# A change to a kernel

A Trainium2 kernel in raw Bass. Each change is traced through the code before it is run; then its result is given, and at the end why.

## The inputs

From the reference program:

~~~python
kernel_name = 'mk_macaron_d1_jaxref_r4_a7f883'
_drawn_inputs = setup_inputs
def setup_inputs(seed: int=0):
    np.random.seed(seed)
    _w = jnp.asarray
    def _L0_attn_setup():
        import jax, jax.numpy as jnp
        import numpy as np
        HEADS = 16
        EPS = 1e-08
        def _attention(x, Wq, Wkv, Wo, heads=HEADS, causal=True, eps=EPS):
            B, N, D = x.shape
            dh = D // heads
            q = x @ Wq.T
            k, v = jnp.split(x @ Wkv.T, 2, axis=-1)
            def split_heads(t):
                return t.reshape(B, N, heads, dh).transpose(0, 2, 1, 3)
            q, k, v = map(split_heads, (q, k, v))
            q = q * dh ** (-0.5)
            sim = jnp.einsum('bhid,bhjd->bhij', q, k)
            mask_value = -jnp.finfo(sim.dtype).max
            if causal:
                causal_mask = jnp.triu(jnp.ones((N, N), dtype=bool), 1)
                sim = jnp.where(causal_mask, mask_value, sim)
            m = jax.lax.stop_gradient(jnp.max(sim, axis=-1, keepdims=True))
            e = jnp.exp(sim - m)
            num = jnp.einsum('bhij,bhjd->bhid', e, v)
            den = jnp.sum(e, axis=-1, keepdims=True) + eps
            out = num / den
            out = out.transpose(0, 2, 1, 3).reshape(B, N, D)
            return out @ Wo.T
        key = jax.random.key(seed)
        k0, k1, k2, k3 = jax.random.split(key, 4)
        B, N, D = (2, 512, 256)
        x = jax.random.normal(k0, (B, N, D), jnp.float32)
        Wq = jax.random.normal(k1, (D, D), jnp.float32) * 0.02
        Wkv = jax.random.normal(k2, (2 * D, D), jnp.float32) * 0.02
        Wo = jax.random.normal(k3, (D, D), jnp.float32) * 0.02
        return {'x': x, 'Wq': Wq, 'Wkv': Wkv, 'Wo': Wo}
    _L0_attn_in = _L0_attn_setup()
    def _L0_ffn_setup():
        import jax, jax.numpy as jnp
        import numpy as np
        H = 256
        E = 8
        B, S = (4, 512)
        key = jax.random.key(seed)
        k1, k2, k3, k4 = jax.random.split(key, 4)
        x = jax.random.normal(k1, (B, S, H), dtype=jnp.float32)
        wg = jax.random.normal(k2, (H, E), dtype=jnp.float32) * 0.02
        W = jax.random.normal(k3, (E, H, H), dtype=jnp.float32) * 0.02
        b = jax.random.normal(k4, (E, H), dtype=jnp.float32) * 0.02
        return {'x': x, 'wg': wg, 'W': W, 'b': b}
    _L0_ffn_in = _L0_ffn_setup()
    _d = {'L0_attn_x': _L0_attn_in['x'], 'L0_attn_Wq': _L0_attn_in['Wq'], 'L0_attn_Wkv': _L0_attn_in['Wkv'], 'L0_attn_Wo': _L0_attn_in['Wo'], 'L0_ffn_wg': _L0_ffn_in['wg'], 'L0_ffn_W': _L0_ffn_in['W'], 'L0_ffn_b': _L0_ffn_in['b']}
    _x0 = _d['L0_attn_x']
    _d['L0_attn_x'] = jax.random.normal(jax.random.fold_in(jax.random.key(seed), 1), (2, 2048, 256), dtype=_x0.dtype)
    del _x0
    return _d
def setup_inputs(seed=0):
    import zlib
    import numpy as np
    out = dict(_drawn_inputs(seed))
    spreads = {}
    factors = {'L0_attn_Wq': 8.0, 'L0_attn_Wkv': 8.0, 'L0_attn_Wo': 8.0, 'L0_ffn_b': 8.0}
    for name, (base, spread) in spreads.items():
        noise = np.random.default_rng([zlib.crc32(name.encode()), seed]).standard_normal(out[name].shape)
        drawn = base * np.exp(spread * noise) if base else spread * noise
        out[name] = jnp.asarray(drawn.astype(out[name].dtype))
    for name, factor in factors.items():
        out[name] = (out[name] * factor).astype(out[name].dtype)
    return out
~~~

## The kernel

This version passes the check below. Parts that the changes do not touch are left out, as marked.

~~~python
from contextlib import ExitStack
import concourse.bass as bass
from concourse import mybir
P = 128
BATCH, SEQ, D = 2, 2048, 256
HEADS, EXPERTS = 16, 8
DH = D // HEADS
TOKENS = BATCH * SEQ
TILES = TOKENS // P
CAP = TOKENS // EXPERTS
KC = D // P
BT = 4
BLOCK = BT * P
BLOCKS = TOKENS // BLOCK
LN_EPS = 1e-5
DEN_EPS = 1e-8
SCALE = DH ** -0.5
NEG = -3.0e38
GH = 4
GROUPS = BATCH * HEADS // GH
GF = GH * DH
PARTS = 3
ROWS = 6 * DH
AROWS = ROWS + PARTS
WIN = 512
# ... lines 26 to 29 left out
ERING = 4
CHUNKS = [(t, h, c, min(WIN, (t + 1) * P - c * WIN))
          for t in range(QT) for h in range(GH) for c in range(t // BT + 1)]
NC_ = len(CHUNKS)
EARLY_T = 12
EARLY_CHUNKS = sum(1 for c in CHUNKS if c[0] < EARLY_T)
# ... lines 36 to 41 stand in the diff
ACT = mybir.ActivationFunctionType
AX = mybir.AxisListType
F32 = mybir.dt.float32
BF16 = mybir.dt.bfloat16
I32 = mybir.dt.int32
ds = bass.ds
class Core:
    pass
def sems(nc, stack, *names):
    return [stack.enter_context(nc.semaphore(n)) for n in names]
def in_pairs(eng, count, body):
    for s in range(2):
        body(0, s)
    with eng.Fori(1, count // 2) as k:
        for s in range(2):
            body(k, s)
def wait_free(eng, sem, value):
    if not isinstance(value, int) or value:
        eng.wait_ge(sem, value)
# ... lines 61 to 89 stand in the diff
        def _(pool):
            nc.gpsimd.memset(m.ident_f[:, :], 0.0).then_inc(made, 1)
            nc.gpsimd.memset(m.ident_b[:, :], 0.0).then_inc(made, 1)
            nc.gpsimd.memset(m.before[:, :], 1.0).then_inc(made, 1)
            nc.gpsimd.memset(m.maskneg[:, :], 0.0).then_inc(made, 1)
            pool.wait_ge(made, 4)
            nc.gpsimd.affine_select(out=m.ident_f[:, :], in_=m.ident_f[:, :], compare_op=ALU.not_equal, fill=1.0,
                                    base=0, pattern=[[-1, P]], channel_multiplier=1).then_inc(made, 1)
            nc.gpsimd.affine_select(out=m.ident_b[:, :], in_=m.ident_b[:, :], compare_op=ALU.not_equal, fill=1.0,
                                    base=0, pattern=[[-1, P]], channel_multiplier=1).then_inc(made, 1)
            nc.gpsimd.affine_select(out=m.before[:, :], in_=m.before[:, :], compare_op=ALU.is_gt, fill=0.0,
                                    base=0, pattern=[[1, P]], channel_multiplier=-1).then_inc(made, 1)
            nc.gpsimd.affine_select(out=m.maskneg[:, :], in_=m.maskneg[:, :], compare_op=ALU.is_ge, fill=NEG,
                                    base=WIN - P, pattern=[[-1, WIN]], channel_multiplier=1).then_inc(made, 1)
            for e in range(EXPERTS):
                nc.gpsimd.memset(m.rank[:, :, e:e + 1], float(EXPERTS - e)).then_inc(made, 1)
class Moments:
    def __init__(self, nc, stack, tag, m, rounds):
        def sb(name, shape):
            return stack.enter_context(nc.sbuf_tensor(f"{tag}_{name}", shape, F32))
# ... lines 110 to 113 left out
        self.st_done, self.sum_done, self.step, self.var_done, self.rstd_done = sems(
            nc, stack, *(f"{tag}_{n}" for n in ("st_done", "sum_done", "mo_step", "var_done", "rstd_done")))
    def vector(self, dve, r):
        nc, at = self.nc, slice(r * self.n, (r + 1) * self.n)
        a, b, c, d = (self.work[:, n, at] for n in range(4))
        for i in range(at.start, at.stop):
            nc.vector.bn_stats(self.stats[:, i, :], self.m.X[:, i, :]).then_inc(self.st_done, 1)
# ... lines 121 to 130 left out
        nc.vector.scalar_tensor_tensor(out=a, in0=c, scalar=1.0 / D, in1=d, op0=ALU.mult, op1=ALU.add)\
            .then_inc(self.step, 1)
        dve.wait_ge(self.step, 3 * r + 3)
        nc.vector.tensor_scalar(self.var_eps[:, at], a, LN_EPS, None, ALU.add).then_inc(self.var_done, 1)
    def gpsimd(self, pool, r):
        at = slice(r * self.n, (r + 1) * self.n)
        pool.wait_ge(self.var_done, r + 1)
        self.nc.gpsimd.tensor_tensor(self.rstd[:, at], self.var_eps[:, at], self.m.neghalf[:, at], ALU.pow)\
            .then_inc(self.rstd_done, 1)
# ... lines 140 to 147 stand in the diff
        def sb(name, shape, dt):
            return st.enter_context(nc.sbuf_tensor(f"{tag}_{name}", shape, dt))
        def sem(*names):
            return sems(nc, st, *(f"{tag}_{n}" for n in names))
        mo = Moments(nc, st, tag, m, ROUNDS)
        rows = sb("rows", [P, TILES, ROW], F32)
        xt = sb("xt", [P, 2, 2, KC, BLOCK], F32)
        wg = sb("wg", [P, KC, EXPERTS], F32)
        z, ez, pick, ranked, at = (sb(n, [P, ROUNDS, RT, EXPERTS], F32) for n in ("z", "ez", "pick", "ranked", "at"))
        mask = sb("mask", [P, ROUNDS, RT, EXPERTS], BF16)
        before = sb("count", [P, ROUNDS + 1, EXPERTS], F32)
        lmax, se, gate, cm, loc, keep, locc, base, slotf, drop = (
            sb(n, [P, ROUNDS, RT], F32) for n in
            ("lmax", "se", "gate", "cm", "loc", "keep", "locc", "base", "slotf", "drop"))
        slot = sb("slot", [P, TILES], I32)
# ... lines 163 to 167 left out
        ye = sb("ye", [P, 2, BT, D], F32)
        xtp = st.enter_context(nc.psum_tensor(f"{tag}_xtp", [P, 2, KC, BLOCK], F32))
        pos = st.enter_context(nc.psum_tensor(f"{tag}_pos", [P, ROUNDS, P], F32))
        yp = st.enter_context(nc.psum_tensor(f"{tag}_yp", [P, 2, 2 * D], F32))
        lgp = st.enter_context(nc.psum_tensor(f"{tag}_lg", [P, 2 * D], F32))
        lg = [lgp[:, 0:RE], yp[:, 0, 0:RE]]
        (wg_loaded, counted, numbered, xn_ready, xtp_ready, xt_ready, lg_ready, chain, z_ready, ez_ready,
         mask_ready, pos_ready, slot_ready, scattered, w_loaded, xe_in0, xe_in1, xetp_ready, xet_ready, yp_ready,
         yp_read, ye_ready, marks_ready, added0, added1, x_stored, passed) = sem(
            "wg_loaded", "counted", "numbered", "xn_ready", "xtp_ready", "xt_ready", "lg_ready", "chain", "z_ready",
            "ez_ready", "mask_ready", "pos_ready", "slot_ready", "scattered", "w_loaded", "xe_in0", "xe_in1",
            "xetp_ready", "xet_ready", "yp_ready", "yp_read", "ye_ready", "marks_ready", "added0", "added1",
            "x_stored", "passed")
        xe_in, added = (xe_in0, xe_in1), (added0, added1)
        block = st.enter_context(nc.Block())
# ... lines 183 to 190 stand in the diff
                wait_free(sp, marks_ready, k * 2)
                sp.dma_start(xe[:, s, :, :], xs[ds((k * 2 + s) * CAP, CAP), :].rearrange("(t p) d -> p t d", p=P))\
                    .then_inc(xe_in[s], 16)
            in_pairs(sp, EXPERTS, step)
        @block.vector
        def _(dve):
# ... lines 197 to 201 left out
            def normalise(r):
                dve.wait_ge(mo.rstd_done, r + 1)
                for i in range(r * RT, (r + 1) * RT):
                    mo.normalise(rows[:, i, 0:D], i).then_inc(xn_ready, 1)
            def route(r):
# ... lines 207 to 232 left out
                link(nc.vector.tensor_reduce(loc[:, r, :], pick[:, r, :, :], AX.X, ALU.add))
                link(nc.vector.tensor_scalar(keep[:, r, :], loc[:, r, :], float(CAP), None, ALU.is_lt))
                link(nc.vector.scalar_tensor_tensor(out=rows[:, tiles, D + 1], in0=gate[:, r, :], scalar=0.5,
                                                    in1=keep[:, r, :], op0=ALU.mult, op1=ALU.mult))
                link(nc.vector.tensor_tensor(slotf[:, r, :], base[:, r, :], loc[:, r, :], ALU.add))
                link(nc.vector.tensor_scalar(drop[:, r, :], keep[:, r, :], -2.0 * TOKENS, 2.0 * TOKENS,
                                             ALU.mult, ALU.add))
                nc.vector.tensor_tensor(slot[:, tiles], slotf[:, r, :], drop[:, r, :], ALU.add)\
# ... lines 241 to 250 stand in the diff
            route(ROUNDS - 1)
            dve.wait_ge(w_loaded, 32)
            def step(k, s):
                e = k * 2 + s
                dve.wait_ge(xe_in[s], k * 16 + 16)
                wait_free(dve, added[s], k * (16 * BT))
                nc.vector.tensor_copy(marks[:, s, :, :], xe[:, s, :, D:ROW]).then_inc(marks_ready, 1)
                for u in range(2):
                    dve.wait_ge(yp_ready, e * 2 + (u + 1))
                    pair = ye[:, s, 2 * u:2 * u + 2, :]
                    nc.vector.tensor_tensor(pair, yp[:, u, :].rearrange("p (t d) -> p t d", d=D),
                                            bias[:, ds(e, 1), :].to_broadcast([P, 2, D]), ALU.add).then_inc(yp_read, 1)
                    if u == 0:
                        dve.wait_ge(marks_ready, e + 1)
                    dve.wait_ge(yp_read, e * 2 + (u + 1))
                    for t in range(2 * u, 2 * u + 2):
                        nc.vector.tensor_scalar(ye[:, s, t, :], ye[:, s, t, :], marks[:, s, t, 1:2], None, ALU.mult)\
                            .then_inc(ye_ready, 1)
            in_pairs(dve, EXPERTS, step)
        @block.gpsimd
        def _(pool):
            nc.gpsimd.iota(rows[:, :, D].bitcast(I32), pattern=[[P, TILES]], base=0, channel_multiplier=1)\
                .then_inc(numbered, 1)
            pool.wait_ge(numbered, 1)
            def scatter(r):
                pool.wait_ge(slot_ready, r + 1)
                for i in range(r * RT, (r + 1) * RT):
                    nc.gpsimd.indirect_dma_start(
                        out=xs[:, :], out_offset=bass.IndirectOffsetOnAxis(ap=slot[:, i:i + 1], axis=0),
                        in_=rows[:, i, :], in_offset=None, bounds_check=TOKENS - 1,
                        oob_is_err=False).then_inc(scattered, 16)
            mo.gpsimd(pool, 0)
            mo.gpsimd(pool, 1)
# ... lines 284 to 292 stand in the diff
                    nc.gpsimd.indirect_dma_start(
                        out=target, out_offset=bass.IndirectOffsetOnAxis(ap=marks[:, s, t, 0:1].bitcast(I32), axis=0),
                        in_=ye[:, s, t, :], in_offset=None, bounds_check=TOKENS - 1, oob_is_err=False,
                        compute_op=ALU.add).then_inc(added[s], 16)
            in_pairs(pool, EXPERTS, step)
            for s in range(2):
                pool.wait_ge(added[s], EXPERTS // 2 * BT * 16)
        @block.scalar
        def _(act):
            act.dma_start(weights[:, :, :, :], io["w_t"].rearrange("e (c p) f -> p e c f", p=P)).then_inc(w_loaded, 16)
            act.dma_start(bias[:, :, :], io["b"].unsqueeze(0).to_broadcast([P, EXPERTS, D])).then_inc(w_loaded, 16)
# ... lines 304 to 306 left out
            for r in range(ROUNDS):
                for b in range(2):
                    act.wait_ge(xtp_ready, 2 * r + b + 1)
                    if r >= 2:
                        act.wait_ge(lg_ready, r - 1)
                    nc.scalar.activation(xt[:, r % 2, b, :, :], xtp[:, b, :, :], ACT.Copy).then_inc(xt_ready, 1)
# ... lines 313 to 323 stand in the diff
                for b in range(2):
                    for t in range(BT):
                        i = 2 * BT * r + b * BT + t
                        if t == 0:
                            pe.wait_ge(xn_ready, i + BT)
                            if r:
                                pe.wait_ge(xt_ready, 2 * r - 1 + b)
                        for c in range(KC):
                            last = pe.transpose(xtp[:, b, c, t * P:(t + 1) * P], rows[:, i, c * P:(c + 1) * P],
                                                m.ident_f[:, :])
                    last.then_inc(xtp_ready, 1)
                for b in range(2):
                    pe.wait_ge(xt_ready, 2 * r + b + 1)
                    for t in range(BT):
                        i = b * BT + t
                        for c in range(KC):
                            last = pe.matmul(lg[r % 2][:, i * EXPERTS:(i + 1) * EXPERTS], xt[:, r % 2, b, c, t * P:(t + 1) * P],
                                             wg[:, c, :], start=(c == 0), stop=(c == KC - 1))
                last.then_inc(lg_ready, 1)
            def count(r):
# ... lines 344 to 351 left out
                for i in range(RT):
                    last = pe.matmul(pos[:, r, RE:RE + EXPERTS], m.ones_b[:, :], mask[:, r, i, :], start=(i == 0),
                                     stop=(i == RT - 1))
                last.then_inc(pos_ready, 1)
# ... lines 356 to 361 left out
            pe.wait_ge(w_loaded, 32)
            pe.wait_ge(xt_ready, 2 * ROUNDS)
            def step(k, s):
# ... lines 365 to 367 left out
                for c in range(KC):
                    for t in range(BT):
                        last = pe.transpose(xtp[:, s, c, t * P:(t + 1) * P], xe[:, s, t, c * P:(c + 1) * P],
                                            m.ident_f[:, :])
                last.then_inc(xetp_ready, 1)
                pe.wait_ge(xet_ready, e + 1)
                for u in range(2):
                    if not isinstance(e, int) or e:
                        pe.wait_ge(yp_read, e * 2 + (u - 1))
                    for t in range(2):
                        for c in range(KC):
                            tok = (2 * u + t) * P
                            last = pe.matmul(yp[:, u, t * D:(t + 1) * D], xet[:, s, c, tok:tok + P],
                                             weights[:, ds(e, 1), c, :], start=(c == 0), stop=(c == KC - 1))
# ... lines 382 to 388 stand in the diff
        mo = Moments(nc, st, "pr", m, ROUNDS)
        ring = sb("ring", [P, 2, BT, D], F32)
        xt = sb("xt", [P, 2, KC, BLOCK], F32)
        w = sb("w", [P, 3, KC, D], F32)
        parts = sb("parts", [P, 2, 2, PARTS, KC * BLOCK], BF16)
        rest = sb("rest", [P, 2, 2, KC * BLOCK], F32)
        vals = sb("vals", [P, 2, BT, D], F32)
        xtp = st.enter_context(nc.psum_tensor("pr_xtp", [P, KC, BLOCK], F32))
        qkp = [st.enter_context(nc.psum_tensor(f"pr_{n}p", [P, KC * BLOCK], F32)) for n in "qk"]
        vp = st.enter_context(nc.psum_tensor("pr_vp", [P, BT, D], F32))
        (w_loaded, xn_ready, xtp_ready, xt_ready, v_ready, v_out, stored0, stored1, filled) = sems(
            nc, st, *(f"pr_{n}" for n in ("w_loaded", "xn_ready", "xtp_ready", "xt_ready", "v_ready", "v_out",
                                          "stored0", "stored1", "filled")))
        x_in = sems(nc, st, *(f"pr_x_in{r}" for r in range(ROUNDS)))
        qk_ready = sems(nc, st, "pr_q_ready", "pr_k_ready")
        part1 = sems(nc, st, "pr_q_part1", "pr_k_part1")
        rest1 = sems(nc, st, "pr_q_rest", "pr_k_rest")
        part2 = sems(nc, st, "pr_q_part2", "pr_k_part2")
        part3 = sems(nc, st, "pr_q_part3", "pr_k_part3")
        stored = (stored0, stored1)
        dmas = 3
        scale = (SCALE, 1.0)
# ... lines 411 to 426 stand in the diff
                    dve.wait_ge(part1[n], j + 1)
                    nc.vector.scalar_tensor_tensor(out=rest[:, s, n, :], in0=qkp[n][:, :], scalar=scale[n], in1=first,
                                                   op0=ALU.mult, op1=ALU.subtract).then_inc(rest1[n], 1)
                    dve.wait_ge(rest1[n], j + 1)
# ... lines 431 to 497 stand in the diff
                    for n in range(2):
                        sp.wait_ge(part3[n], j + 1)
                        sp.dma_start(m.QK[n][ds(j, 1), :, :].rearrange("o (x p) t -> p (o x) t", p=P),
                                     parts[:, s, n, :, :].rearrange("p a (c t) -> p (a c) t", c=KC))\
                            .then_inc(stored[s], 16)
                    sp.wait_ge(v_out, j + 1)
                    sp.dma_start(m.VALUES[ds(j * BT, BT), :, :].rearrange("t p f -> p t f"), vals[:, s, :, :])\
                        .then_inc(stored[s], 16)
            for s in range(2):
                sp.wait_ge(stored[s], BLOCKS // 2 * dmas * 16)
def attend(nc, m):
    with ExitStack() as st:
        def sb(name, shape, dt):
            return st.enter_context(nc.sbuf_tensor(f"at_{name}", shape, dt))
        def ps(name, shape, dt=F32):
            return st.enter_context(nc.psum_tensor(f"at_{name}", shape, dt))
# ... lines 514 to 526 left out
        (scores_ready, exp_done, pv_done, masked, job_ready, job_read, max_step, rows_ready, rows_stored, rows_early,
         rows_late, o_out, norm_step, v_in, v_laid, passed) = sems(nc, st, *(f"at_{n}" for n in (
             "scores_ready", "exp_done", "pv_done", "masked", "job_ready", "job_read", "max_step", "rows_ready",
             "rows_stored", "rows_early", "rows_late", "o_out", "norm_step", "v_in", "v_laid", "passed")))
        quarter = [sems(nc, st, *(f"at_in{s}_{w}" for w in range(WINS))) for s in range(2)]
        block = st.enter_context(nc.Block())
# ... lines 533 to 562 left out
        def raised(g, per, plus=0):
# ... lines 564 to 566 left out
        def per_group(g, per, plus=0):
# ... lines 568 to 587 left out
        def _(sp):
            def load(b, hg, s, earlier):
# ... lines 590 to 599 left out
                if earlier is not None:
                    sp.wait_ge(v_laid, earlier)
                sp.dma_start(v_raw[:, :, :], m.VALUES[b * QT:(b + 1) * QT, :, ds(hg * GF, GF)]
                             .rearrange("k p f -> p k f")).then_inc(v_in, 16)
            def max_rows_in(g, s, early):
# ... lines 605 to 607 left out
                if not isinstance(g, int) or g:
                    wait_alone(sp, rows_early if early else rows_late, per_group(g, 16), passed)
                wait_alone(sp, rows_ready, done, passed)
                sp.dma_start(dram.rearrange("c r x -> r c x"), max_rows[0:(w1 - w0) * GH * BT, :, :])\
                    .then_inc(rows_stored, 16)
                sp.wait_ge(rows_stored, done * 16)
                sp.dma_start(Q[s][ROWS:AROWS, w0:w1, :, :].rearrange("c w h t -> c (w h t)"),
                             dram.rearrange("c r x -> c (r x)")).then_inc(rows_early if early else rows_late, 16)
            def step(g, s, nxt, nb=None, nh=None):
                max_rows_in(g, s, False)
                if nxt:
                    max_rows_in(g + 1, 1 - s, True)
                if nb is not None:
                    sp.wait_ge(pv_done, raised(g, NU, NU))
                    load(nb, nh, s, g + 2)
# ... lines 623 to 633 left out
        def _(pool):
# ... lines 635 to 638 left out
            def step(g, s, nxt):
                for n, (w, kb) in enumerate(UNITS):
                    off = kb * P - w * WIN
                    if nxt and n == NU // 2:
                        lay_values(g + 1, 1 - s)
                    if off < 0:
                        continue
                    wait_alone(pool, exp_done, raised(g, 2 * NU, 2 * n + 2), passed)
                    tri = ex[n % ERING][:, :, off:off + P]
                    nc.gpsimd.affine_select(out=tri, in_=tri, compare_op=ALU.is_ge, fill=0.0, base=0,
                                            pattern=[[0, GH], [1, P]], channel_multiplier=-1).then_inc(masked, 1)
# ... lines 650 to 652 left out
        def _(act):
            def window_out(g, w, job):
# ... lines 655 to 657 left out
                nc.scalar.activation(osb[:, :], sums[:, :], ACT.Copy).then_inc(o_out, 1)
            def step(g, s, nxt):
                def turned(w):
                    return jobs_done(g, number_of(nxt, ("window", w - 1)) + 1)
                for n, (w, kb) in enumerate(UNITS):
                    off = max(0, kb * P - w * WIN)
                    act.wait_ge(pv_done, raised(g, NU, n - ERING + 1))
                    for half in range(2):
                        act.wait_ge(scores_ready, per_group(g, 2 * NU, 2 * n + half + 1))
                        nc.scalar.activation(ex[n % ERING][:, 2 * half:2 * half + 2, off:WIN],
                                             score[half][:, :, off:WIN], ACT.Exp).then_inc(exp_done, 1)
                    if n == 0 and not first(g):
                        window_out(g - 1, WINS - 1, jobs_done(g, number_of(True, ("window", WINS - 2)) + 1 - PER_GROUP))
                    if w > 0 and kb == 0:
                        window_out(g, w - 1, None if w == 1 and first(g) else turned(w - 1))
                if not nxt:
                    window_out(g, WINS - 1, turned(WINS - 1))
# ... lines 675 to 677 left out
        def _(dve):
# ... lines 679 to 694 left out
            def split(g, s, early, read, turned):
                r0, r1 = (0, EARLY_T * GH) if early else (EARLY_T * GH, QT * GH)
                n = r1 - r0
                done = [0]
                start = per_group(g, 2 * 5, 0 if early else 5)
                def link(ins):
                    done[0] += 1
                    ins.then_inc(max_step, 1)
                    dve.wait_ge(max_step, start + done[0])
                dve.wait_ge(job_read, read)
                link(nc.vector.tensor_reduce(neg_max[:, 0:n], part_max[s][:, r0:r1, :], AX.X, ALU.max, negate=True))
                if turned is not None:
                    dve.wait_ge(job_ready, turned)
                link(nc.vector.tensor_copy(max_parts[:, 0, 0:n], neg_max[:, 0:n]))
                link(nc.vector.tensor_tensor(left[:, 0:n], neg_max[:, 0:n], max_parts[:, 0, 0:n], ALU.subtract))
                link(nc.vector.tensor_copy(max_parts[:, 1, 0:n], left[:, 0:n]))
                link(nc.vector.tensor_tensor(max_parts[:, 2, 0:n], left[:, 0:n], max_parts[:, 1, 0:n], ALU.subtract))
# ... lines 712 to 720 left out
            def normalise(at, g, number, w):
                dve.wait_ge(job_ready, jobs_done(at, number + 1))
                start = per_group(g, 2 * WINS, 2 * w)
                view = bank[number % RING][:, :].rearrange("p (t h a f) -> p (t h) a f", t=BT, h=GH, a=2)
                nc.vector.tensor_scalar(den[:, 0, :], view[:, :, 1, 0:1].rearrange("p n f -> p (n f)"), DEN_EPS, None,
                                        ALU.add).then_inc(norm_step, 1)
                dve.wait_ge(norm_step, start + 1)
                nc.vector.reciprocal(den[:, 1, :], den[:, 0, :]).then_inc(norm_step, 1)
                dve.wait_ge(norm_step, start + 2)
                nc.vector.tensor_tensor(
                    m.AT[:, ds(g * QT + w * BT, BT), :].rearrange("p t (h d) -> p (t h) d", h=GH), view[:, :, 0, :],
                    den[:, 1, :].unsqueeze(2).to_broadcast([P, BT * GH, DH]), ALU.mult).then_inc(job_read, 1)
# ... lines 733 to 768 left out
        def _(pe):
# ... lines 770 to 780 left out
            def rows(g, number, early, split_count):
# ... lines 782 to 784 left out
                for c in range(PARTS):
                    last = pe.transpose(bank[number % RING][0:n, c * P // 2:(c + 1) * P // 2].bitcast(BF16),
                                        max_parts[:, c, 0:n], m.ident_b[:, :])
                last.then_inc(job_ready, 1)
            def window(at, g, number, w):
                free(at, number)
                pe.wait_ge(o_out, raised(g, WINS, w + 1))
                for t in range(BT):
                    last = pe.transpose(bank[number % RING][:, t * P:(t + 1) * P], osb[:, t * P:(t + 1) * P],
                                        m.ident_f[:, :])
                last.then_inc(job_ready, 1)
            def pv(g, s, n):
# ... lines 797 to 805 left out
                for h in range(GH):
                    last = pe.matmul(sums[32 * h:32 * h + 32, off:WIN], V[s][:, kb * GH + h, :],
                                     ex[n % ERING][:, h, off:WIN],
                                     start=(kb == 0), stop=(kb == (w + 1) * WIN // P - 1))
                last.then_inc(pv_done, 1)
# ... lines 811 to 813 left out
            def step(g, s, nxt, visit, next_visit):
# ... lines 815 to 828 left out
                for n, (w, kb) in enumerate(UNITS):
# ... lines 830 to 833 left out
                    for half in range(2):
                        pe.wait_ge(exp_done, raised(g, 2 * NU, 2 * n - 1 + half))
                        for h in range(2):
                            hh = 2 * half + h
                            last = pe.matmul(score[half][:, h, off:WIN], K[s][:, kb // BT, hh, kb % BT * P:(kb % BT + 1) * P],
                                             Q[s][:, w, hh, off:WIN], start=True, stop=True)
                        last.then_inc(scores_ready, 1)
# ... lines 841 to 866 left out
def output(nc, m, io):
    with ExitStack() as st:
        def sb(name, shape, dt):
            return st.enter_context(nc.sbuf_tensor(f"op_{name}", shape, dt))
        rows = sb("rows", [P, 2, BT, D], F32)
        at = sb("at", [P, 2, KC, BLOCK], F32)
        wo = sb("wo", [P, KC, D], F32)
        atp = st.enter_context(nc.psum_tensor("op_atp", [P, 2, KC, BLOCK], F32))
        yp = st.enter_context(nc.psum_tensor("op_yp", [P, 2, BT, D], F32))
        w_loaded, rows_ready, atp_ready, at_ready, y_ready, x_ready = sems(
            nc, st, *(f"op_{n}" for n in ("w_loaded", "rows_ready", "atp_ready", "at_ready", "y_ready", "x_ready")))
        half = BLOCKS // BATCH
        block = st.enter_context(nc.Block())
        @block.sync
        def _(sp):
            sp.dma_start(wo[:, :, :], io["wo_t"].rearrange("(c p) f -> p c f", p=P)).then_inc(w_loaded, 16)
        @block.scalar
        def _(act):
            def gather(j):
                b, k = divmod(j, half)
                if j >= 2:
                    act.wait_ge(atp_ready, j - 1)
                src = m.AT[:, b * GH * QT:(b + 1) * GH * QT, :].rearrange("p (g t) f -> p t g f", g=GH)
                nc.scalar.activation(rows[:, j % 2, :, :].rearrange("p t (g f) -> p t g f", g=GH),
                                     src[:, k * BT:(k + 1) * BT, :, :], ACT.Copy).then_inc(rows_ready, 1)
            gather(0)
            for j in range(BLOCKS):
                if j + 1 < BLOCKS:
                    gather(j + 1)
                act.wait_ge(atp_ready, j + 1)
                if j >= 2:
                    act.wait_ge(y_ready, j - 1)
                nc.scalar.activation(at[:, j % 2, :, :], atp[:, j % 2, :, :], ACT.Copy).then_inc(at_ready, 1)
        @block.tensor
        def _(pe):
            def turn(j):
                pe.wait_ge(rows_ready, j + 1)
                if j >= 2:
                    pe.wait_ge(at_ready, j - 1)
                for c in range(KC):
                    for t in range(BT):
                        last = pe.transpose(atp[:, j % 2, c, t * P:(t + 1) * P], rows[:, j % 2, t, c * P:(c + 1) * P],
                                            m.ident_f[:, :])
                last.then_inc(atp_ready, 1)
            turn(0)
            pe.wait_ge(w_loaded, 16)
            for j in range(BLOCKS):
# ... lines 914 to 918 left out
                for t in range(BT):
                    for c in range(KC):
                        last = pe.matmul(yp[:, j % 2, t, :], at[:, j % 2, c, t * P:(t + 1) * P], wo[:, c, :],
                                         start=(c == 0), stop=(c == KC - 1))
                last.then_inc(y_ready, 1)
        @block.vector
        def _(dve):
            for j in range(BLOCKS):
                dve.wait_ge(y_ready, j + 1)
                xb = m.X[:, j * BT:(j + 1) * BT, :]
                nc.vector.tensor_tensor(xb, yp[:, j % 2, :, :], xb, ALU.add).then_inc(x_ready, 1)
def build(nc, io):
    with ExitStack() as st:
        def sb(name, shape, dt, stack=st):
            return stack.enter_context(nc.sbuf_tensor(name, shape, dt))
        def dram(name, shape, dt):
            return nc.dram_tensor(name, shape, dt, kind="Internal").ap()
        m = Core()
        m.X = sb("X", [P, TILES, D], F32)
# ... lines 938 to 940 left out
        m.before = sb("before", [P, P], BF16)
        m.maskneg = sb("maskneg", [P, WIN], F32)
        m.neghalf = sb("neghalf", [P, TILES], F32)
        m.rank = sb("rank", [P, TILES, EXPERTS], F32)
        m.XS = [dram(f"slots{n}", (TOKENS, ROW), F32) for n in range(2)]
        m.SUM = dram("sum", (TOKENS, D), F32)
        m.QK = [dram(n, (BLOCKS, PARTS * D, BLOCK), BF16) for n in ("q_parts", "k_parts")]
# ... lines 948 to 955 stand in the diff
            m.V = [sb(f"v{s}", [P, QT * GH, 2 * DH], F32, mid) for s in range(2)]
            m.part_max = [sb(f"pm{s}", [P, QT * GH, WINS], F32, mid) for s in range(2)]
            project(nc, m, io)
# ... lines 959 to 965 stand in the diff
    from concourse.bass_utils import run_bass_kernel_spmd
    def get(name):
        return np.asarray(inputs[name])
    def by_dim(w):
        return w.T.reshape(D, HEADS // GH, GH, DH).transpose(0, 1, 3, 2).reshape(D, D)
    wkv = get("L0_attn_Wkv")
    arrays = {
        "x": get("L0_attn_x").reshape(TOKENS, D),
        "wq_t": by_dim(get("L0_attn_Wq")),
        "wk_t": by_dim(wkv[:D]),
        "wv_t": wkv[D:].T,
# ... lines 977 to 983 left out
    io = {n: nc.dram_tensor(n, a.shape, mybir.dt.from_np(a.dtype), kind="ExternalInput").ap()
          for n, a in arrays.items()}
    io["out"] = nc.dram_tensor("out", (TOKENS, D), F32, kind="ExternalOutput").ap()
# ... lines 987 to 989 left out
~~~

## The check

Each version is built for the chip and then run in the instruction-level simulator with its race detector on. The run must end, and the outputs must be finite and agree with the reference within bounds. A version can fail by a data race, a semaphore race, a deadlock, NaN or inf, wrong values, a read of memory that it has not written, or a refusal by the build. The simulator fills memory that was never written with NaN and refuses most reads of bytes that still belong to an earlier tile. The race detector takes semaphore waits and drains, with what follows from them, as order. Queue order serves between TensorE's matmuls and transposes, except in the row-tile case below; on another engine it does not order a compute instruction's write after an earlier compute instruction's read, whatever the distance. It also counts as data races, when nothing orders them, two engines on one PSUM bank and 32-partition quadrant, reads included; two matmuls from different row tiles of one tiling mode into one bank and quadrant; and two Pool instructions in which different Q7 cores both read or both write the same 16 partitions, the cores being counted from each operand's start partition. A wait on an engine's compute instruction covers its earlier compute instructions. Most reads of SBUF or PSUM bytes last written under another tensor's name are refused, padding included.

## Change 1, to the kernel above

~~~diff
--- before.py
+++ after.py
@@ -36,6 +36,7 @@
 RING = 3
 AHEAD = 20
 EARLY_JOB = EARLY_CHUNKS + 6
+ROUNDS = 4
 ROW = D + 2
 NOBODY = 1 << 24
 ALU = mybir.AluOpType
@@ -61,29 +62,28 @@
 def wait_alone(eng, sem, value, passed):
     eng.wait_ge(sem, value)
     eng.sem_inc(passed, 1)
+def fill_slots(eng, m, xs, filled):
+    per = P * (TILES // 4)
+    for k in range(4):
+        eng.dma_start(xs[k * per:(k + 1) * per, :].rearrange("(p a) d -> p (a d)", p=P),
+                      m.empty[:, :, :].rearrange("p a d -> p (a d)")).then_inc(filled, 16)
 def constants(nc, m, io):
     with ExitStack() as st:
-        empty = st.enter_context(nc.sbuf_tensor("empty", [P, TILES // 4, ROW], F32))
-        made, zeroed, stored, ones_made = sems(nc, st, "c_made", "c_zeroed", "c_stored", "c_ones")
+        made, zeroed, ones_made = sems(nc, st, "c_made", "c_zeroed", "c_ones")
         block = st.enter_context(nc.Block())
-        per = P * (TILES // 4)
+        per = TILES // ROUNDS
         @block.sync
         def _(sp):
-            sp.dma_start(m.X[:, :, :], io["x"].rearrange("(i p) d -> p i d", p=P)).then_inc(stored, 16)
+            for r in range(ROUNDS):
+                sp.dma_start(m.X[:, r * per:(r + 1) * per, :],
+                             io["x"][r * per * P:(r + 1) * per * P, :].rearrange("(i p) d -> p i d", p=P))\
+                    .then_inc(m.x_in[r], 16)
             sp.wait_ge(zeroed, 2)
-            for xs in m.XS:
-                for k in range(4):
-                    sp.dma_start(xs[k * per:(k + 1) * per, :].rearrange("(p a) d -> p (a d)", p=P),
-                                 empty[:, :, :].rearrange("p a d -> p (a d)")).then_inc(stored, 16)
-        @block.scalar
-        def _(act):
-            act.dma_start(m.SUM.rearrange("(p a) d -> p (a d)", p=P), io["x"].rearrange("(p a) d -> p (a d)", p=P))\
-                .then_inc(stored, 16)
-            act.wait_ge(stored, (2 * 4 + 2) * 16)
+            fill_slots(sp, m, m.XS[0], m.filled[0])
         @block.vector
         def _(dve):
-            nc.vector.memset(empty[:, :, 0:D], 0.0).then_inc(zeroed, 1)
-            nc.vector.memset(empty[:, :, D:ROW].bitcast(I32), NOBODY).then_inc(zeroed, 1)
+            nc.vector.memset(m.empty[:, :, 0:D], 0.0).then_inc(zeroed, 1)
+            nc.vector.memset(m.empty[:, :, D:ROW].bitcast(I32), NOBODY).then_inc(zeroed, 1)
             nc.vector.memset(m.ones_b[:, :], 1.0).then_inc(ones_made, 1)
             nc.vector.memset(m.neghalf[:, :], -0.5).then_inc(ones_made, 1)
         @block.gpsimd
@@ -140,8 +140,8 @@
     def normalise(self, out, i):
         return self.nc.vector.tensor_scalar(out, self.m.X[:, ds(i, 1), :].rearrange("p o d -> p (o d)"),
                                             self.mean[:, ds(i, 1)], self.rstd[:, ds(i, 1)], ALU.subtract, ALU.mult)
-def moe(nc, m, tag, xs, target, io, last_layer):
-    ROUNDS = 4
+def moe(nc, m, tag, layer, target, io):
+    xs = m.XS[layer]
     RT = TILES // ROUNDS
     RE = RT * EXPERTS
     with ExitStack() as st:
@@ -183,8 +183,10 @@
         @block.sync
         def _(sp):
             sp.dma_start(wg[:, :, :], io["wg"].rearrange("(c p) e -> p c e", p=P)).then_inc(wg_loaded, 16)
-            if last_layer:
-                sp.dma_start(target.rearrange("(i p) d -> p i d", p=P), m.X[:, :, :]).then_inc(x_stored, 16)
+            if layer == 0:
+                for r in range(ROUNDS):
+                    sp.wait_ge(m.x_in[r], 16)
+            sp.dma_start(target.rearrange("(i p) d -> p i d", p=P), m.X[:, :, :]).then_inc(x_stored, 16)
             sp.wait_ge(scattered, 16 * TILES)
             def step(k, s):
                 wait_free(sp, xetp_ready, k * 2)
@@ -241,10 +243,12 @@
                     .then_inc(slot_ready, 1)
             nc.vector.memset(before[:, 0, :], 0.0).then_inc(counted, 1)
             dve.wait_ge(counted, 1)
-            mo.vector(dve, 0)
             for r in range(ROUNDS):
-                if r + 1 < ROUNDS:
-                    mo.vector(dve, r + 1)
+                for ahead in ((0, 1) if r == 0 else (r + 1,)):
+                    if ahead < ROUNDS:
+                        if layer == 0:
+                            dve.wait_ge(m.x_in[ahead], 16)
+                        mo.vector(dve, ahead)
                 normalise(r)
                 if r:
                     route(r - 1)
@@ -284,9 +288,10 @@
             for r in range(ROUNDS):
                 if r + 2 < ROUNDS:
                     mo.gpsimd(pool, r + 2)
+                if r == 0:
+                    pool.wait_ge(m.filled[layer], 16 * 4)
                 scatter(r)
-            if last_layer:
-                pool.wait_ge(x_stored, 16)
+            pool.wait_ge(x_stored, 16)
             def step(k, s):
                 for t in range(BT):
                     wait_alone(pool, ye_ready, (k * 2 + s) * BT + (t + 1), passed)
@@ -313,11 +318,15 @@
                 if r:
                     exps(r - 1)
             exps(ROUNDS - 1)
+            if layer == 0:
+                fill_slots(act, m, m.XS[1], m.filled[1])
             def step(k, s):
                 act.wait_ge(xetp_ready, k * 2 + s + 1)
                 wait_free(act, yp_ready, k * 4)
                 nc.scalar.activation(xet[:, s, :, :], xtp[:, s, :, :], ACT.Copy).then_inc(xet_ready, 1)
             in_pairs(act, EXPERTS, step)
+            if layer == 0:
+                act.wait_ge(m.filled[1], 16 * 4)
         @block.tensor
         def _(pe):
             def logits(r):
@@ -382,7 +391,6 @@
                     last.then_inc(yp_ready, 1)
             in_pairs(pe, EXPERTS, step)
 def project(nc, m, io):
-    ROUNDS = 4
     with ExitStack() as st:
         def sb(name, shape, dt):
             return st.enter_context(nc.sbuf_tensor(f"pr_{name}", shape, dt))
@@ -411,16 +419,17 @@
         block = st.enter_context(nc.Block())
         @block.vector
         def _(dve):
-            for r in range(ROUNDS):
-                dve.wait_ge(x_in[r], 16)
-                mo.vector(dve, r)
-            dve.wait_ge(mo.rstd_done, ROUNDS)
-            def step(k, s):
-                j = k * 2 + s
-                wait_free(dve, xtp_ready, k * 2)
+            def normalise(j):
+                if j % 2 == 0:
+                    dve.wait_ge(mo.rstd_done, j // 2 + 1)
+                if j >= 2:
+                    dve.wait_ge(xtp_ready, j - 1)
                 for t in range(BT):
-                    mo.normalise(ring[:, s, t, :], j * BT + t).then_inc(xn_ready, 1)
-                wait_free(dve, stored[s], k * (dmas * 16))
+                    mo.normalise(ring[:, j % 2, t, :], j * BT + t).then_inc(xn_ready, 1)
+            def split(j):
+                s = j % 2
+                if j >= 2:
+                    dve.wait_ge(stored[s], j // 2 * (dmas * 16))
                 for n in range(2):
                     first, second, third = (parts[:, s, n, c, :] for c in range(PARTS))
                     dve.wait_ge(qk_ready[n], j + 1)
@@ -431,67 +440,89 @@
                     nc.vector.tensor_copy(second, rest[:, s, n, :]).then_inc(part2[n], 1)
                     dve.wait_ge(part2[n], j + 1)
                     nc.vector.tensor_tensor(third, rest[:, s, n, :], second, ALU.subtract).then_inc(part3[n], 1)
-            in_pairs(dve, BLOCKS, step)
+            for r in range(2):
+                dve.wait_ge(x_in[r], 16)
+                mo.vector(dve, r)
+            normalise(0)
+            for j in range(BLOCKS):
+                if j + 1 < BLOCKS:
+                    normalise(j + 1)
+                split(j)
+                if j % 2 == 0 and j // 2 + 2 < ROUNDS:
+                    r = j // 2 + 2
+                    dve.wait_ge(x_in[r], 16)
+                    mo.vector(dve, r)
         @block.gpsimd
         def _(pool):
+            for r in range(2):
+                mo.gpsimd(pool, r)
             for n, fill in enumerate([(m.K[s][ROWS:AROWS, :, :, :], 1.0) for s in range(2)]
                                      + [(m.V[s][:, :, DH:2 * DH], 1.0) for s in range(2)]
                                      + [(m.part_max[s][:, :, :], NEG) for s in range(2)]):
                 if n:
                     pool.wait_ge(filled, n)
                 nc.gpsimd.memset(*fill).then_inc(filled, 1)
-            for r in range(ROUNDS):
-                mo.gpsimd(pool, r)
+                if n == 3:
+                    mo.gpsimd(pool, 2)
+            mo.gpsimd(pool, 3)
         @block.scalar
         def _(act):
-            def step(k, s):
-                j = k * 2 + s
+            for n, name in enumerate(("wq_t", "wk_t", "wv_t")):
+                act.dma_start(w[:, n, :, :], io[name].rearrange("(c p) f -> p c f", p=P)).then_inc(w_loaded, 16)
+            def copy_turned(j):
                 act.wait_ge(xtp_ready, j + 1)
-                wait_free(act, v_ready, k * 2)
-                nc.scalar.activation(xt[:, s, :, :], xtp[:, :, :], ACT.Copy).then_inc(xt_ready, 1)
-                wait_free(act, stored[s], k * (dmas * 16))
+                if j >= 2:
+                    act.wait_ge(v_ready, j - 1)
+                nc.scalar.activation(xt[:, j % 2, :, :], xtp[:, :, :], ACT.Copy).then_inc(xt_ready, 1)
+            copy_turned(0)
+            for j in range(BLOCKS):
+                if j + 1 < BLOCKS:
+                    copy_turned(j + 1)
+                if j >= 2:
+                    act.wait_ge(stored[j % 2], j // 2 * (dmas * 16))
                 for n in range(2):
                     act.wait_ge(qk_ready[n], j + 1)
-                    nc.scalar.activation(parts[:, s, n, 0, :], qkp[n][:, :], ACT.Copy, scale=scale[n])\
+                    nc.scalar.activation(parts[:, j % 2, n, 0, :], qkp[n][:, :], ACT.Copy, scale=scale[n])\
                         .then_inc(part1[n], 1)
                 act.wait_ge(v_ready, j + 1)
-                nc.scalar.activation(vals[:, s, :, :], vp[:, :, :], ACT.Copy).then_inc(v_out, 1)
-            in_pairs(act, BLOCKS, step)
+                nc.scalar.activation(vals[:, j % 2, :, :], vp[:, :, :], ACT.Copy).then_inc(v_out, 1)
         @block.tensor
         def _(pe):
-            pe.wait_ge(w_loaded, 16 * 3)
-            def step(k, s):
-                j = k * 2 + s
+            def turn(j):
                 pe.wait_ge(xn_ready, j * BT + BT)
-                wait_free(pe, xt_ready, j)
                 for c in range(KC):
                     for t in range(BT):
-                        last = pe.transpose(xtp[:, c, t * P:(t + 1) * P], ring[:, s, t, c * P:(c + 1) * P],
+                        last = pe.transpose(xtp[:, c, t * P:(t + 1) * P], ring[:, j % 2, t, c * P:(c + 1) * P],
                                             m.ident_f[:, :])
                 last.then_inc(xtp_ready, 1)
+            turn(0)
+            pe.wait_ge(w_loaded, 16 * 3)
+            for j in range(BLOCKS):
+                s = j % 2
                 pe.wait_ge(xt_ready, j + 1)
+                if j + 1 < BLOCKS:
+                    turn(j + 1)
                 for n in range(2):
-                    wait_free(pe, rest1[n], j)
+                    if j:
+                        pe.wait_ge(rest1[n], j)
                     for co in range(KC):
                         for c in range(KC):
                             last = pe.matmul(qkp[n][:, co * BLOCK:(co + 1) * BLOCK], w[:, n, c, co * P:(co + 1) * P],
                                              xt[:, s, c, :], start=(c == 0), stop=(c == KC - 1))
                     last.then_inc(qk_ready[n], 1)
-                wait_free(pe, v_out, j)
+                if j:
+                    pe.wait_ge(v_out, j)
                 for t in range(BT):
                     for c in range(KC):
                         last = pe.matmul(vp[:, t, :], xt[:, s, c, t * P:(t + 1) * P], w[:, 2, c, :],
                                          start=(c == 0), stop=(c == KC - 1))
                 last.then_inc(v_ready, 1)
-            in_pairs(pe, BLOCKS, step)
         @block.sync
         def _(sp):
             per = TOKENS // ROUNDS
             for r in range(ROUNDS):
                 sp.dma_start(m.X[:, r * TILES // ROUNDS:(r + 1) * TILES // ROUNDS, :],
                              m.SUM[r * per:(r + 1) * per, :].rearrange("(i p) d -> p i d", p=P)).then_inc(x_in[r], 16)
-            for n, name in enumerate(("wq_t", "wk_t", "wv_t")):
-                sp.dma_start(w[:, n, :, :], io[name].rearrange("(c p) f -> p c f", p=P)).then_inc(w_loaded, 16)
             with sp.Fori(0, BLOCKS // 2) as k:
                 for s in range(2):
                     j = k * 2 + s
@@ -948,8 +979,12 @@
         m.VALUES = dram("values", (TILES, P, D), F32)
         m.MAXROWS = [dram("max_early", (PARTS, GH * EARLY_T, P), BF16),
                      dram("max_late", (PARTS, GH * (QT - EARLY_T), P), BF16)]
-        constants(nc, m, io)
-        moe(nc, m, "f0", m.XS[0], m.SUM, io, False)
+        m.x_in = sems(nc, st, *(f"x_in{r}" for r in range(ROUNDS)))
+        m.filled = sems(nc, st, "filled0", "filled1")
+        with ExitStack() as early:
+            m.empty = sb("empty", [P, TILES // 4, ROW], F32, early)
+            constants(nc, m, io)
+            moe(nc, m, "f0", 0, m.SUM, io)
         with ExitStack() as mid:
             m.Q = [sb(f"q{s}", [AROWS, WINS, GH, WIN], BF16, mid) for s in range(2)]
             m.K = [sb(f"k{s}", [AROWS, WINS, GH, WIN], BF16, mid) for s in range(2)]
@@ -959,7 +994,7 @@
             m.AT = sb("AT", [P, GROUPS * QT, GF], F32, mid)
             attend(nc, m)
             output(nc, m, io)
-        moe(nc, m, "f1", m.XS[1], io["out"], io, True)
+        moe(nc, m, "f1", 1, io["out"], io)
 def kernel(**inputs):
     import numpy as np
     import concourse.bacc as bacc
~~~

### Trace

1. The hunks, in order.
- `ROUNDS = 4` becomes global.
- `fill_slots` is new; `constants` loads `m.X` in four DMAs on `m.x_in[r]`, fills only `XS[0]` on `filled[0]`, and loses the `SUM` copy and the wait on `stored`.
- `moe` takes `layer`.
- `moe` SP: waits on `x_in` in layer 0, stores `m.X` to `target` in both layers (`x_stored`).
- `moe` DVE: `x_in[ahead]` before `mo.vector`.
- `moe` Pool: waits on `filled[layer]` and `x_stored`.
- `moe` ACT: fills `XS[1]` from `m.empty`, waits on `filled[1]`.
- `project`: the local `ROUNDS` goes.
- `project` DVE, Pool, ACT, PE: unrolled and pipelined one block ahead (`ring`, `xtp`, `xt`, `parts`, `qkp`, `vp`, `vals`); weight loads move from SP to ACT.
- `build`: `x_in`, `filled`, and `m.empty` in an `early` stack.

2. Is `m.X` read before it lands? DVE round 0 waits `x_in[0]`, `x_in[1]`; rounds 1 and 2 wait `x_in[2]`, `x_in[3]`; round 3 has `ahead` = 4 and skips. `normalise(r)` follows those waits. SP waits all four at 16 before its store. Each semaphore has one DMA, so 16 means landed.

3. Is `m.empty` ordered? `sp.wait_ge(zeroed, 2)` precedes the `XS[0]` fill. The removed `act.wait_ge(stored, ...)` is replaced by `x_in`, `filled[0]`, `filled[1]` and `x_stored`. The ACT fill in `moe` has no wait on `zeroed`. Its chain runs: memsets on DVE, later DVE normalise raising `xn_ready`, PE transposes raising `xtp_ready`, `act.wait_ge(xtp_ready, ...)`. A wait on a DVE instruction covers the earlier ones, so the memsets come first. Before `early` frees the buffer, Pool has seen `filled[0]` = 64 and ACT `filled[1]` = 64.

4. Slots and target. Scatter(0) follows `filled[layer]` ≥ 64, four DMAs of 16; in layer 1 the value already stands at 64. The `xe` loads follow `scattered` = 512. The accumulating DMAs follow `pool.wait_ge(x_stored, 16)`. In layer 0 `m.X` equals `x`, with row `i*P+p` laid as `(i p) d`, the same content as the removed copy. `project` overwrites `m.X` only after the block in which Pool waited for that store.

5. `mo.gpsimd` rounds in `moe`: Pool runs 0, 1, then 2, the fill wait, scatter(0), then 3. DVE issues vector(2) at r=1 before `route(0)`, and vector(3) at r=2 after it; `normalise(3)` needs Pool round 3, which follows scatter(0), which needs route(0), issued earlier. No cycle forms.

6. `project`, buffer `xtp` (single). `turn` lost `wait_free(pe, xt_ready, j)`. In the loop `pe.wait_ge(xt_ready, j + 1)` stands before `turn(j + 1)`: j=0 waits 1 (copy 0 done), j=3 waits 4, j=6 waits 7 before turn(7). Each transpose set follows the ACT read of the previous one, and `copy_turned(j)` waits `xtp_ready` ≥ j+1.

7. `ring` and `xt`. `normalise(j)` waits `xtp_ready` ≥ j−1: j=2 waits 1 (turn 0, slot 0), j=7 waits 6 (turn 5, slot 1). `copy_turned(j)` waits `v_ready` ≥ j−1: j=2 waits 1, the last reader of `xt` slot 0; queue order on TensorE covers the q/k matmuls before it. `normalise(j)` needs round j//2: tiles 4j..4j+3 lie in round j//2 of 8 tiles, and even j waits `rstd_done` ≥ j//2+1; odd j reuses that wait.

8. `parts`, `vals`, `qkp`, `vp`. ACT and DVE both wait `stored[s]` ≥ j//2·48: j=2 waits 48, j=5 waits 96, j=7 waits 144. Could another block's DMAs fill the count? Block j's stores wait on `part3` and `v_out` ≥ j+1, which follow these waits, so the count is exact. PE rewrites `qkp[n]` after `rest1[n]` ≥ j, which follows `part1` and thus the ACT read; DVE reads only after `part1`, so the two engines are never on that bank together. `vp` is rewritten after `v_out` ≥ j. `rest` slot s was last read by `third` of block j−2; the `stored` wait follows `part3`, which closes that reuse.

9. Deadlock by hand. DVE: vec0, vec1, norm0, norm1, split0, vec2, norm2, split1, norm3, split2, vec3, norm4. PE: turn0, [xt 1] turn1, qk0, v0, [xt 2] turn2, qk1. ACT: copy0, copy1, parts0, vals0, copy2, parts1. split0 needs parts0, which follows copy1, which needs turn1 and norm1: issued earlier. turn2 needs norm2, after split0, which needs only qk0. norm4 needs Pool round 2, placed after memset n=3 and needing vec2. norm6, at j=5, needs round 3 and vec3 from j=2. At j=7 no lookahead remains and `xt_ready` reaches 8.

10. DVE neighbours in `mo.vector`, now separated by other work. Rounds use disjoint slices `at`; the printed `step` wait is `3 * r + 3`, and rounds still run in order 0..3. Lines 121 to 130 are left out. `m.X` tile reads by `normalise` follow `x_in[r]` ≥ 16 for their round.

11. Pool neighbours. `mo.gpsimd(pool, 0)` and `(pool, 1)` now stand first, and the n=0 memset of `m.K[0][ROWS:AROWS]` follows with no wait, since `if n:` skips it. ROWS = 96, AROWS = 99: it writes partitions 96..98. Is it ordered after round 1? Round 1 increments `rstd_done`, on which Pool never waits. In the old order the K memsets came first and the later `filled` waits put them ahead of every round.

12. Does that pair conflict? The Trainium skill, GPSIMD Engine Reference, states that consecutive Pool instructions are no barrier between Q7 cores. The check counts cores from each operand's start partition. The `pow` writes `rstd[:, at]` from partition 0, so partitions 96..111 go to core 6. The memset starts at partition 96, so that chunk goes to core 0. Two different cores write the same 16 partitions in two unordered Pool instructions; the rule as stated names partitions, not bytes. Could another chain order them? DVE waits `rstd_done`, but Pool's only waits before the memset are on `var_done` ≥ 1 and 2, raised by vec0 and vec1, which precede any `rstd_done` wait on DVE. The pair is a data race under the check's rule.

13. The later Pool placements. Round 2 follows memset n=3 (`V[1]`, start 0, same core numbering), after `filled` ≥ 3, which covers both K memsets. Round 3 follows n=5 likewise. The n=1 memset waits `filled` ≥ 1, covering n=0 and what precedes it. Only n=0 against rounds 0 and 1 is open.

14. Weights. Three ACT DMAs raise `w_loaded` to 48; PE waits 48 after turn0 and before the first matmul. ACT is a legal DMA queue. Space: `m.empty` is 8·258·4 = 8256 bytes a partition, now live through `moe` f0; some buffers there are in lines left out, so the total cannot be formed.

15. Weighing. Semaphore counts, slot reuse and issue order in steps 2 to 10 close. The open fault is step 12: the K memset from partition 96 directly after two full-partition `pow` instructions, with no wait, on every schedule. The forecast is a data race in `project`, met after `moe` f0 has run.

Verdict before the run: it fails with a data race (chance of passing: 12 in 100).

### Result

The version failed with a data race.

~~~text
RaceCondition: Serialization hazard (Pool instruction with Q7 core 6 writing SBUF partitions 96-111 then Pool instruction with Q7 core 0 writing SBUF partitions 96-111): the earlier instruction is Pool instruction #93 and engine Pool is only synchronized with Pool instructions through #91 when the current instruction issues; two Q7 cores both reading, or both writing, the same 16 SBUF partitions at the same time can corrupt data and hang the Pool engine (seen on trn2 hardware). Make the Pool engine wait for the earlier instruction's completion before it issues the current one.
Earlier instruction:
I-1422 :  PL TensorTensor wait:S[pr_var_done]>=2 out=[dt.float32@pr_rstd_set+8:[[32, 128], [1, 8]]] in=[dt.float32@pr_var_eps_set+8:[[32, 128], [1, 8]], dt.float32@neghalf_set+8:[[32, 128], [1, 8]]] op=AluOpType.pow  update:S[pr_rstd_done]++1
Current instruction:
I-1423 :  PL Memset out=[dt.bfloat16@k0_set+786432:[[8192, 3], [1, 8192]]] mode=Const constant=16256  update:S[pr_filled]++1
~~~

## Trying a fix

Step 12 found this fault: Pool instruction #93, round 1's `pow` at `pr_rstd` +8, writes partitions 96-111 on core 6; the unwaited `k0` memset writes them on core 0. Pool needs `rstd_done` at 2 before that memset, covering round 0 as well.

~~~diff
--- before.py
+++ after.py
@@ -457,4 +457,5 @@
             for r in range(2):
                 mo.gpsimd(pool, r)
+            pool.wait_ge(mo.rstd_done, 2)
             for n, fill in enumerate([(m.K[s][ROWS:AROWS, :, :, :], 1.0) for s in range(2)]
                                      + [(m.V[s][:, :, DH:2 * DH], 1.0) for s in range(2)]
~~~

The two rounds raise `rstd_done` to 2, so the wait completes both `pow` instructions before any K memset. They need only DVE rounds 0 and 1, issued first, so no cycle forms. Rounds 2 and 3 follow `filled` waits that cover both K memsets, and their neighbours start at partition 0. No space is added. The remaining risk is a fault later in `project`, in `attend` or in the second `moe`, which this run never reached. Chance of passing: 87 in 100.

The patched version passed the check.

The run confirms that no later fault in `project`, `attend` or the second `moe` fails the check; the patched version was not run on a chip. The patch cures the fault with a real completion order. It gives up only the overlap of the first K memset with the two `pow` instructions, and the hoisted rounds stay. No other printed place needs mending; no hunk was tested alone.

## Why change 1 failed

The deciding rule comes from the check and the message: two Pool instructions in which different Q7 cores both read or both write the same 16 partitions need a wait or an explicit drain between them, even on different tensors. Here both write. Before the change the memsets came first, and `pool.wait_ge(filled, n)` up to 5 covered both `K` fills before any round.

The Trainium skill, GPSIMD Engine Reference, agrees that consecutive Pool instructions are no barrier. The message reports corruption and hangs on trn2.

The trace in hindsight. Step 12 decided it, with step 11, which found the missing wait.

Step 9 is wrong in "split0, which needs only qk0": `split(0)` also waits on `part1[n]` ≥ 1, raised by ACT after `copy_turned(1)` and so after `turn(1)`. No cycle follows from it.

Steps 3 and 4 rested on an order between blocks that is not printed, and steps 5 and 10 on left-out lines. Step 14 left the space for `m.empty`, 8256 bytes a partition, open. The patched version differs from the failing one by one wait only, and its pass settles what steps 3, 4, 5 and 10 rested on in the simulator, along with step 13's later Pool placements. The trace named no second fault, and the run showed none.

To carry over. When Pool instructions are reordered, list the start partition of each one's operands. Where two instructions both read or both write the same 16 partitions and the start partitions give them to different Q7 cores, as with a memset from partition 96 after a write from partition 0, check that the later one is ordered after the completion of the earlier one. A loop whose first trip skips its wait is one place to look once other work is moved ahead of it.
